# Reordering the third tile's first dense layer around the fourth tile's feature products, with the matching scalar-engine order

A Trainium2 kernel in raw Bass, reviewed for correctness before it was run.

## The reference

~~~python
import numpy as np
import jax
import jax.numpy as jnp
def _softmax(x, axis=-1):
    return jax.nn.softmax(x, axis=axis)
def _gelu(x):
    return jax.nn.gelu(x, approximate=True)
def _silu(x):
    return jax.nn.silu(x)
def _sigmoid(x):
    return jax.nn.sigmoid(x)
def _layernorm(x, axis=-1, eps=1e-05):
    m = jnp.mean(x, axis=axis, keepdims=True)
    v = jnp.var(x, axis=axis, keepdims=True)
    return (x - m) / jnp.sqrt(v + eps)
def _scatter_add(tgt, idx, src, axis=0):
    return tgt.at[idx].add(src)
def _segment_sum(src, seg, n):
    return jax.ops.segment_sum(src, seg, n)
kernel_name = 'mk_dlrm_tower_d1_rec_r8_c0591b'
def setup_inputs(seed: int=0):
    np.random.seed(seed)
    _w = jnp.asarray
    def _rec_inputs():
        import jax
        import jax.numpy as jnp
        _tk = jax.random.key(seed)
        ids = jnp.stack([jax.random.randint(jax.random.fold_in(_tk, 200 + f), (512,), 0, v, jnp.int32) for f, v in enumerate([125000, 1000, 1000, 12500, 1000, 1000, 12500, 1250, 12500, 12500, 12500, 1000, 1250, 1000, 1000, 12500, 1000, 12500, 1250, 12500, 12500, 1250, 1000, 1000, 1000, 1000])], axis=1)
        tbl_0 = 0.05 * jax.random.normal(jax.random.fold_in(_tk, 500 + 0), (125000, 128), jnp.float32)
        tbl_1 = 0.05 * jax.random.normal(jax.random.fold_in(_tk, 500 + 1), (1000, 128), jnp.float32)
        tbl_2 = 0.05 * jax.random.normal(jax.random.fold_in(_tk, 500 + 2), (1000, 128), jnp.float32)
        tbl_3 = 0.05 * jax.random.normal(jax.random.fold_in(_tk, 500 + 3), (12500, 128), jnp.float32)
        tbl_4 = 0.05 * jax.random.normal(jax.random.fold_in(_tk, 500 + 4), (1000, 128), jnp.float32)
        tbl_5 = 0.05 * jax.random.normal(jax.random.fold_in(_tk, 500 + 5), (1000, 128), jnp.float32)
        tbl_6 = 0.05 * jax.random.normal(jax.random.fold_in(_tk, 500 + 6), (12500, 128), jnp.float32)
        tbl_7 = 0.05 * jax.random.normal(jax.random.fold_in(_tk, 500 + 7), (1250, 128), jnp.float32)
        tbl_8 = 0.05 * jax.random.normal(jax.random.fold_in(_tk, 500 + 8), (12500, 128), jnp.float32)
        tbl_9 = 0.05 * jax.random.normal(jax.random.fold_in(_tk, 500 + 9), (12500, 128), jnp.float32)
        tbl_10 = 0.05 * jax.random.normal(jax.random.fold_in(_tk, 500 + 10), (12500, 128), jnp.float32)
        tbl_11 = 0.05 * jax.random.normal(jax.random.fold_in(_tk, 500 + 11), (1000, 128), jnp.float32)
        tbl_12 = 0.05 * jax.random.normal(jax.random.fold_in(_tk, 500 + 12), (1250, 128), jnp.float32)
        tbl_13 = 0.05 * jax.random.normal(jax.random.fold_in(_tk, 500 + 13), (1000, 128), jnp.float32)
        tbl_14 = 0.05 * jax.random.normal(jax.random.fold_in(_tk, 500 + 14), (1000, 128), jnp.float32)
        tbl_15 = 0.05 * jax.random.normal(jax.random.fold_in(_tk, 500 + 15), (12500, 128), jnp.float32)
        tbl_16 = 0.05 * jax.random.normal(jax.random.fold_in(_tk, 500 + 16), (1000, 128), jnp.float32)
        tbl_17 = 0.05 * jax.random.normal(jax.random.fold_in(_tk, 500 + 17), (12500, 128), jnp.float32)
        tbl_18 = 0.05 * jax.random.normal(jax.random.fold_in(_tk, 500 + 18), (1250, 128), jnp.float32)
        tbl_19 = 0.05 * jax.random.normal(jax.random.fold_in(_tk, 500 + 19), (12500, 128), jnp.float32)
        tbl_20 = 0.05 * jax.random.normal(jax.random.fold_in(_tk, 500 + 20), (12500, 128), jnp.float32)
        tbl_21 = 0.05 * jax.random.normal(jax.random.fold_in(_tk, 500 + 21), (1250, 128), jnp.float32)
        tbl_22 = 0.05 * jax.random.normal(jax.random.fold_in(_tk, 500 + 22), (1000, 128), jnp.float32)
        tbl_23 = 0.05 * jax.random.normal(jax.random.fold_in(_tk, 500 + 23), (1000, 128), jnp.float32)
        tbl_24 = 0.05 * jax.random.normal(jax.random.fold_in(_tk, 500 + 24), (1000, 128), jnp.float32)
        tbl_25 = 0.05 * jax.random.normal(jax.random.fold_in(_tk, 500 + 25), (1000, 128), jnp.float32)
        _rk = jax.random.fold_in(_tk, 7)
        r_bottom_output = -0.000520686 + 1.00062 * jax.random.normal(jax.random.fold_in(_rk, 101), (512, 128), jnp.float32)
        W_top1 = 0.0456912 * jax.random.normal(jax.random.fold_in(_tk, 801), (479, 512), jnp.float32)
        W_top2 = 0.0441942 * jax.random.normal(jax.random.fold_in(_tk, 802), (512, 256), jnp.float32)
        W_top3 = 0.0625 * jax.random.normal(jax.random.fold_in(_tk, 803), (256, 1), jnp.float32)
        b_top1 = jnp.zeros((512,), jnp.float32)
        b_top2 = jnp.zeros((256,), jnp.float32)
        return (r_bottom_output, ids, tbl_0, tbl_1, tbl_2, tbl_3, tbl_4, tbl_5, tbl_6, tbl_7, tbl_8, tbl_9, tbl_10, tbl_11, tbl_12, tbl_13, tbl_14, tbl_15, tbl_16, tbl_17, tbl_18, tbl_19, tbl_20, tbl_21, tbl_22, tbl_23, tbl_24, tbl_25, W_top1, b_top1, W_top2, b_top2, W_top3)
    r_bottom_output, ids, tbl_0, tbl_1, tbl_2, tbl_3, tbl_4, tbl_5, tbl_6, tbl_7, tbl_8, tbl_9, tbl_10, tbl_11, tbl_12, tbl_13, tbl_14, tbl_15, tbl_16, tbl_17, tbl_18, tbl_19, tbl_20, tbl_21, tbl_22, tbl_23, tbl_24, tbl_25, W_top1, b_top1, W_top2, b_top2, W_top3 = _rec_inputs()
    def _L0_rec_setup():
        import jax, jax.numpy as jnp
        import numpy as np
        NUM_FEATURES = 27
        _TRIU_I, _TRIU_J = np.triu_indices(NUM_FEATURES, k=1)
        key = jax.random.key(seed)
        k1, k2 = jax.random.split(key)
        bottom_output = jax.random.normal(k1, (2048, 128), dtype=jnp.float32)
        embeddings = jax.random.normal(k2, (2048, 26, 128), dtype=jnp.float32)
        return {'bottom_output': bottom_output, 'embeddings': embeddings}
    _L0_rec_all = _L0_rec_setup()
    _L0_rec_in = {k: v for k, v in _L0_rec_all.items() if k in ()}
    del _L0_rec_all
    return {'r_bottom_output': r_bottom_output, 'ids': ids, 'tbl_0': tbl_0, 'tbl_1': tbl_1, 'tbl_2': tbl_2, 'tbl_3': tbl_3, 'tbl_4': tbl_4, 'tbl_5': tbl_5, 'tbl_6': tbl_6, 'tbl_7': tbl_7, 'tbl_8': tbl_8, 'tbl_9': tbl_9, 'tbl_10': tbl_10, 'tbl_11': tbl_11, 'tbl_12': tbl_12, 'tbl_13': tbl_13, 'tbl_14': tbl_14, 'tbl_15': tbl_15, 'tbl_16': tbl_16, 'tbl_17': tbl_17, 'tbl_18': tbl_18, 'tbl_19': tbl_19, 'tbl_20': tbl_20, 'tbl_21': tbl_21, 'tbl_22': tbl_22, 'tbl_23': tbl_23, 'tbl_24': tbl_24, 'tbl_25': tbl_25, 'W_top1': W_top1, 'b_top1': b_top1, 'W_top2': W_top2, 'b_top2': b_top2, 'W_top3': W_top3}
def reference(r_bottom_output, ids, tbl_0, tbl_1, tbl_2, tbl_3, tbl_4, tbl_5, tbl_6, tbl_7, tbl_8, tbl_9, tbl_10, tbl_11, tbl_12, tbl_13, tbl_14, tbl_15, tbl_16, tbl_17, tbl_18, tbl_19, tbl_20, tbl_21, tbl_22, tbl_23, tbl_24, tbl_25, W_top1, b_top1, W_top2, b_top2, W_top3):
    import jax
    import jax.numpy as jnp
    def _L0_rec_ref(bottom_output, embeddings):
        import jax, jax.numpy as jnp
        import numpy as np
        NUM_FEATURES = 27
        _TRIU_I, _TRIU_J = np.triu_indices(NUM_FEATURES, k=1)
        all_emb = jnp.concatenate([bottom_output[:, None, :], embeddings], axis=1)
        gram = jnp.einsum('bfd,bgd->bfg', all_emb, all_emb)
        return gram[:, _TRIU_I, _TRIU_J]
    e = jnp.stack([tbl_0[ids[:, 0]], tbl_1[ids[:, 1]], tbl_2[ids[:, 2]], tbl_3[ids[:, 3]], tbl_4[ids[:, 4]], tbl_5[ids[:, 5]], tbl_6[ids[:, 6]], tbl_7[ids[:, 7]], tbl_8[ids[:, 8]], tbl_9[ids[:, 9]], tbl_10[ids[:, 10]], tbl_11[ids[:, 11]], tbl_12[ids[:, 12]], tbl_13[ids[:, 13]], tbl_14[ids[:, 14]], tbl_15[ids[:, 15]], tbl_16[ids[:, 16]], tbl_17[ids[:, 17]], tbl_18[ids[:, 18]], tbl_19[ids[:, 19]], tbl_20[ids[:, 20]], tbl_21[ids[:, 21]], tbl_22[ids[:, 22]], tbl_23[ids[:, 23]], tbl_24[ids[:, 24]], tbl_25[ids[:, 25]]], axis=1)
    z = _L0_rec_ref(r_bottom_output, e)
    z = z.reshape(z.shape[0], -1)
    h = jnp.concatenate([z, r_bottom_output], axis=1)
    h = jnp.maximum(h @ W_top1 + b_top1, 0.0)
    h = jnp.maximum(h @ W_top2 + b_top2, 0.0)
    y = h @ W_top3
    return y
_drawn_inputs = setup_inputs
def setup_inputs(seed=0):
    import zlib
    import numpy as np
    out = dict(_drawn_inputs(seed))
    spreads = {'b_top1': (0.0, 0.1), 'b_top2': (0.0, 0.1)}
    factors = {}
    for name, (base, spread) in spreads.items():
        noise = np.random.default_rng([zlib.crc32(name.encode()), seed]).standard_normal(out[name].shape)
        drawn = base * np.exp(spread * noise) if base else spread * noise
        out[name] = jnp.asarray(drawn.astype(out[name].dtype))
    for name, factor in factors.items():
        out[name] = (out[name] * factor).astype(out[name].dtype)
    return out
~~~

## The kernel before

This version passed the check below.

~~~python
import concourse.bass as bass
from concourse import mybir
from contextlib import ExitStack
BATCH, DIM, TABLES = 512, 128, 26
FEATURES = TABLES + 1
SLOTS = 32
TILE = 128
TILES = BATCH // TILE
HID1, HID2 = 512, 256
TURN = 4
STRIPS = 4
STRIP_ITEMS = TILE // STRIPS
BANDS = (FEATURES - 1) // 2
FIRSTS_PER_CHUNK = 9
CHUNKS = FEATURES // FIRSTS_PER_CHUNK
CHUNK_ROWS = FIRSTS_PER_CHUNK * BANDS
BIAS_ROW = CHUNK_ROWS
PICKED = [1, 2, 4, 5, 11, 13, 14, 16, 22, 23, 24, 25]
PICKS = len(PICKED)
WHOLE = PICKS - 2
PARTS = [(i, 0, 2) for i in range(WHOLE)] + [(WHOLE, 0, 1), (WHOLE + 1, 0, 1), (WHOLE, 1, 2), (WHOLE + 1, 1, 2)]
SIDE = 256
COUPLES = PICKS // 2
GATHERED = [f for f in range(TABLES) if f not in PICKED]
ORDER = PICKED + GATHERED
PICK_ROWS = 1000
RPP = BIG_RPP = -(-PICK_ROWS // 128)
BIG_COUPLES = []
RAWS = 3
WARM_UP = 14
NARROW = (0, 1)
ACT_SHARE = {1: 2, 2: 2}
HALF = RPP // 2
FIRST_G = 1 + PICKS
TURNS = [list(range(i, min(i + TURN, FEATURES))) for i in range(FIRST_G, FEATURES, TURN)]
NT = len(TURNS)
def rpp(i):
    return BIG_RPP if i // 2 in BIG_COUPLES else RPP
def leads(i):
    return i in NARROW or i % 2 == 0
def places(i):
    half = rpp(i) // 2
    return list(range(half, rpp(i))) + list(range(1, half)) + [0]
def act_chunks(i):
    return places(i)[rpp(i) - ACT_SHARE.get(i, 1):]
def dve_chunks(i):
    return places(i)[:rpp(i) - ACT_SHARE.get(i, 1)]
def dve_onehots(i):
    return sum(len(dve_chunks(k)) for k in range(i) if leads(k))
def act_onehots(i):
    return sum(len(act_chunks(k)) for k in range(i) if leads(k))
def leader(i):
    return i if leads(i) else i - 1
AFTER_PICK = {2: [(0, 0)], 3: [(0, 1)], 4: [(0, 2)], 5: [(0, 3)], 6: [(1, 0)], 8: [(1, 1)], 9: [(1, 2)]}
TAIL_TURNS = [(1, 3), (2, 0), (2, 1), ("z", 0), (2, 2), (2, 3), ("z", 1), (3, 0), (3, 1), ("z", 2), (3, 2), (3, 3),
              ("z", 3)]
TURN_ORDER = [rows for i in range(PICKS) for rows in AFTER_PICK.get(i, [])] + TAIL_TURNS
PLACE = {what: n for n, what in enumerate(TURN_ORDER)}
BY_ACT = [n < len(TURN_ORDER) - len(TAIL_TURNS) for n in range(len(TURN_ORDER))]
COPIES = [BY_ACT[:n + 1].count(BY_ACT[n]) for n in range(len(TURN_ORDER))]
def dlrm_tower(nc, bottom_turned, ids, picked_ids, picked, tables, w1, w2, b2, w3, out):
    f32, f32r, i32 = mybir.dt.float32, mybir.dt.float32r, mybir.dt.int32
    ALU, ACT = mybir.AluOpType, mybir.ActivationFunctionType
    with ExitStack() as ctx:
        def sb(name, shape, dt=f32):
            return ctx.enter_context(nc.sbuf_tensor(name, shape, dt))
        def ps(name, shape):
            return ctx.enter_context(nc.psum_tensor(name, shape, f32))
        def sem(name):
            return ctx.enter_context(nc.semaphore(name))
        ids_all = sb("ids_all", [128, TILES, TABLES], i32)
        ids_wide = [sb(f"ids_wide{i}", [128, 2, BATCH], i32) for i in range(2)]
        row_int = sb("row_int", [128, RPP], i32)
        row_of = sb("row_of", [128, RPP])
        minus_row = sb("minus_row", [128, RPP])
        distance = sb("distance", [128, 2, BATCH])
        table_raw = [sb(f"table_raw{i}", [128, RPP, DIM]) for i in range(RAWS)]
        table_hi = [sb(f"table_hi{i}", [128, RPP, DIM], f32r) for i in range(2)]
        table_lo = [sb(f"table_lo{i}", [128, RPP, DIM], f32r) for i in range(2)]
        onehot = [sb(f"onehot{i}", [128, RPP, 2, BATCH], f32r) for i in range(2)]
        bottom_t = sb("bottom_t", [128, BATCH])
        rows = [sb(f"rows{i}", [128, FEATURES - FIRST_G, DIM]) for i in range(2)]
        features = sb("features", [128, BATCH // 2, FEATURES, 2])
        grams = sb("grams", [128, FEATURES - 1 + BANDS, SLOTS])
        bands = [sb(f"bands{i}", [128, CHUNKS, CHUNK_ROWS]) for i in range(2)]
        pairs = [sb(f"pairs{i}", [128, CHUNKS, TILE]) for i in range(2)]
        ident = sb("ident", [128, 128])
        w1_sb = sb("w1_sb", [128, CHUNKS + 1, HID1])
        w2_sb = sb("w2_sb", [128, HID1 // 128, HID2])
        b2_sb = sb("b2_sb", [128, HID2 // 128])
        w3_sb = sb("w3_sb", [128, HID2 // 128])
        h1 = sb("h1", [128, HID1 // 128, TILE])
        h2 = sb("h2", [128, HID2 // 128, TILE])
        y_sb = distance[0:1, 0, :]
        turn_ps = [ps(f"turn_ps{i}", [128, TURN, TILE]) for i in range(2)]
        prod_ps = [ps(f"prod_ps{i}", [128, STRIP_ITEMS, SLOTS]) for i in range(2)]
        mlp_ps = [ps(f"mlp_ps{i}", [128, 4, TILE]) for i in range(2)]
        pick_ps = mlp_ps
        def first_row(i):
            return 0
        def compared(i, c):
            if i in NARROW:
                return onehot[i // 2 % 2][:, c, i % 2, :]
            return onehot[i // 2 % 2][:, c, :, :]
        def onehot_of(i, c):
            return compared(i, c) if i in NARROW else compared(i, c)[:, i % 2, :]
        def ids_of(i):
            return ids_wide[i // 2 % 2][:, i % 2, :] if i in NARROW else ids_wide[i // 2 % 2][:]
        def distance_of(i):
            return distance[:, i % 2, :] if i in NARROW else distance[:]
        ids_in = sem("ids_in")
        first_wide_in = sem("first_wide_in")
        wide_in = [sem(f"wide_in{i}") for i in range(2)]
        first_half_in = sem("first_half_in")
        first_hi_ready = sem("first_hi_ready")
        first_lo_ready = sem("first_lo_ready")
        table_in = [sem(f"table_in{i}") for i in range(RAWS)]
        bottom_in = sem("bottom_in")
        w1_in = sem("w1_in")
        mlp_in = sem("mlp_in")
        rows_in = [[sem(f"rows_in{i}_{g}") for g in range(NT)] for i in range(2)]
        ident_zero = sem("ident_zero")
        ident_ready = sem("ident_ready")
        row_int_ready = sem("row_int_ready")
        row_of_ready = sem("row_of_ready")
        minus_row_ready = sem("minus_row_ready")
        distance_ready = sem("distance_ready")
        onehot_act = sem("onehot_act")
        hi_ready = sem("hi_ready")
        lo_ready = sem("lo_ready")
        onehot_ready = sem("onehot_ready")
        picked_done = sem("picked_done")
        picks_ready = sem("picks_ready")
        fills_ready = sem("fills_ready")
        warm_ready = sem("warm_ready")
        bottom_ready = sem("bottom_ready")
        turned = sem("turned")
        turn_dve = sem("turn_dve")
        turn_act = sem("turn_act")
        prods_done = sem("prods_done")
        grams_ready = sem("grams_ready")
        bands_ready = sem("bands_ready")
        h1_done = sem("h1_done")
        h1_ready = sem("h1_ready")
        h2_done = sem("h2_done")
        h2_ready = sem("h2_ready")
        y_done = sem("y_done")
        y_ready = sem("y_ready")
        out_done = sem("out_done")
        block = ctx.enter_context(nc.Block())
        @block.sync
        def _(sp):
            sp.dma_start(ids_all[:], ids).then_inc(ids_in, 16)
            sp.dma_start(table_raw[0][:, HALF:RPP, :], picked[0][:, HALF:RPP, :]).then_inc(first_half_in, 16)
            sp.dma_start(table_raw[0][:, 0:HALF, :], picked[0][:, 0:HALF, :]).then_inc(table_in[0], 16)
            sp.dma_start(ids_wide[0][:, 1, :], picked_ids[0][1].partition_broadcast(128)).then_inc(wide_in[0], 16)
            for i in range(1, PICKS):
                j = (i + 1) // 2
                if i % 2 == 1 and 2 <= j < COUPLES:
                    sp.wait_ge(onehot_ready, dve_onehots(2 * j - 2))
                    sp.wait_ge(distance_ready, act_onehots(2 * j - 2))
                    sp.dma_start(ids_wide[j % 2][:], picked_ids[j].partition_broadcast(128)).then_inc(wide_in[j % 2], 16)
                if i >= RAWS:
                    sp.wait_ge(lo_ready, i - RAWS + 1)
                    sp.wait_ge(hi_ready, i - RAWS + 1)
                sp.dma_start(table_raw[i % RAWS][:, 0:rpp(i), :], picked[i]).then_inc(table_in[i % RAWS], 16)
                if i == 1:
                    sp.dma_start(ids_wide[1][:], picked_ids[1].partition_broadcast(128)).then_inc(wide_in[1], 16)
                if i == 5:
                    sp.dma_start(bottom_t[:], bottom_turned).then_inc(bottom_in, 16)
            for c in range(CHUNKS + 1):
                sp.dma_start(w1_sb[:, c, :], w1[128 * c:128 * c + 128, :]).then_inc(w1_in, 16)
            sp.dma_start(w2_sb[:], w2.rearrange("(c p) n -> p c n", p=128)).then_inc(mlp_in, 16)
            sp.dma_start(b2_sb[:], b2).then_inc(mlp_in, 16)
            sp.dma_start(w3_sb[:], w3).then_inc(mlp_in, 16)
            sp.wait_ge(y_ready, TILES)
            sp.dma_start(out.rearrange("b n -> n b"), y_sb).then_inc(out_done, 16)
            sp.wait_ge(out_done, 16)
        @block.gpsimd
        def _(pool):
            nc.gpsimd.iota(row_int[:], pattern=[[1, RPP]], base=0, channel_multiplier=RPP).then_inc(row_int_ready, 1)
            nc.gpsimd.memset(ident[:], 0.0).then_inc(ident_zero, 1)
            pool.wait_ge(ident_zero, 1)
            nc.gpsimd.affine_select(out=ident[:], in_=ident[:], compare_op=ALU.not_equal, fill=1.0, base=0,
                                    pattern=[[-1, 128]], channel_multiplier=1).then_inc(ident_ready, 1)
            pool.wait_ge(ids_in, 16)
            for t in range(TILES):
                for g, turn in enumerate(TURNS):
                    if t >= 2:
                        pool.wait_ge(turned, PLACE[(t - 2, g)] + 1)
                    for slot in turn:
                        table = ORDER[slot - 1]
                        nc.gpsimd.indirect_dma_start(
                            out=rows[t % 2][:, slot - FIRST_G, :], out_offset=None, in_=tables[table],
                            in_offset=bass.IndirectOffsetOnAxis(ap=ids_all[:, t, table:table + 1], axis=0),
                        ).then_inc(rows_in[t % 2][g], 16)
        def copy_turned(engine_copy, n):
            what, part = TURN_ORDER[n]
            if what == "z":
                return engine_copy(pairs[part % 2][0:CHUNK_ROWS, :, :], turn_ps[n % 2][0:CHUNK_ROWS, 0:CHUNKS, :])
            slots = TURNS[part]
            dst = features[:, bass.ts(what, TILE // 2), slots[0]:slots[-1] + 1, :].rearrange("p b f i -> p f b i")
            return engine_copy(dst, turn_ps[n % 2][:, 0:len(slots), :].rearrange("p f (b i) -> p f b i", i=2))
        @block.vector
        def _(dve):
            def low_half(i, begin, end):
                return nc.vector.tensor_tensor(table_lo[i % 2][:, begin:end, :], table_raw[i % RAWS][:, begin:end, :],
                                               table_hi[i % 2][:, begin:end, :].bitcast(f32), ALU.subtract)
            def pick_operands(i):
                j = i // 2
                if i == 0:
                    dve.wait_ge(first_wide_in, 16)
                elif leads(i):
                    dve.wait_ge(wide_in[j % 2], 16 * (j // 2 + 1))
                if i % 2 == 0 and j >= 2:
                    dve.wait_ge(picked_done, 2 * (j - 1))
                if leads(i):
                    for c in dve_chunks(i):
                        nc.vector.tensor_scalar(compared(i, c), ids_of(i), row_of[:, first_row(i) + c:first_row(i) + c + 1],
                                                None, ALU.is_equal).then_inc(onehot_ready, 1)
                if i == 0:
                    dve.wait_ge(first_half_in, 16)
                    dve.wait_ge(first_hi_ready, 1)
                    low_half(0, HALF, RPP).then_inc(first_lo_ready, 1)
                dve.wait_ge(table_in[i % RAWS], 16 * (i // RAWS + 1))
                dve.wait_ge(hi_ready, i + 1)
                if i >= 2:
                    dve.wait_ge(picked_done, i - 1)
                low_half(i, 0, HALF if i == 0 else rpp(i)).then_inc(lo_ready, 1)
            def turn_out(n):
                dve.wait_ge(turned, n + 1)
                copy_turned(nc.vector.tensor_copy, n).then_inc(turn_dve, 1)
            def grams_out(t):
                dve.wait_ge(prods_done, t + 1)
                by_second = prod_ps[t % 2][:].rearrange("p m c -> p c m")
                if t >= 1:
                    dve.wait_ge(bands_ready, 2 * t)
                nc.vector.transpose(grams[:, 0:FEATURES - 1, :], by_second[:, 1:FEATURES, :]
                                    ).then_inc(grams_ready, 1)
                nc.vector.transpose(grams[:, FEATURES - 1:, :], by_second[:, 0:BANDS, :]
                                    ).then_inc(grams_ready, 1)
            nc.vector.memset(h1[:, 0, :], 0.0).then_inc(warm_ready, 1)
            dve.wait_ge(row_int_ready, 1)
            nc.vector.tensor_copy(row_of[:], row_int[:]).then_inc(row_of_ready, 1)
            for i in range(2):
                nc.vector.memset(pairs[i][96:128, :, :], 1.0).then_inc(fills_ready, 1)
                nc.vector.memset(prod_ps[i][:], 0.0).then_inc(fills_ready, 1)
            dve.wait_ge(row_of_ready, 1)
            for i in range(PICKS):
                pick_operands(i)
            dve.wait_ge(fills_ready, 4)
            turn_out(PLACE[(1, 3)])
            grams_out(0)
            turn_out(PLACE[(2, 0)])
            turn_out(PLACE[(2, 1)])
            turn_out(PLACE[("z", 0)])
            grams_out(1)
            turn_out(PLACE[(2, 2)])
            turn_out(PLACE[(2, 3)])
            turn_out(PLACE[("z", 1)])
            grams_out(2)
            turn_out(PLACE[(3, 0)])
            turn_out(PLACE[(3, 1)])
            turn_out(PLACE[("z", 2)])
            turn_out(PLACE[(3, 2)])
            turn_out(PLACE[(3, 3)])
            grams_out(3)
            turn_out(PLACE[("z", 3)])
        @block.scalar
        def _(act):
            def ids_distance(i, n):
                j = i // 2
                if n == 0:
                    if i == 0:
                        act.wait_ge(first_wide_in, 16)
                    else:
                        act.wait_ge(wide_in[j % 2], 16 * (j // 2 + 1))
                if i >= 2 or n >= 1:
                    act.wait_ge(onehot_act, act_onehots(i) + n)
                row = first_row(i) + act_chunks(i)[n]
                nc.scalar.activation(distance_of(i), ids_of(i), ACT.Abs, bias=minus_row[:, row:row + 1]
                                     ).then_inc(distance_ready, 1)
            def near_onehots(i, n):
                act.wait_ge(distance_ready, act_onehots(i) + n + 1)
                if n == 0 and i >= 4:
                    act.wait_ge(picked_done, 2 * (i // 2 - 1))
                nc.scalar.activation(compared(i, act_chunks(i)[n]), distance_of(i), ACT.Relu, bias=1.0, scale=-4.0
                                     ).then_inc(onehot_act, 1)
            def table_high(i):
                if i == 0:
                    act.wait_ge(first_half_in, 16)
                    nc.scalar.copy(table_hi[0][:, HALF:RPP, :], table_raw[0][:, HALF:RPP, :]
                                   ).then_inc(first_hi_ready, 1)
                act.wait_ge(table_in[i % RAWS], 16 * (i // RAWS + 1))
                if i >= 2:
                    act.wait_ge(picked_done, i - 1)
                end = HALF if i == 0 else rpp(i)
                nc.scalar.copy(table_hi[i % 2][:, 0:end, :], table_raw[i % RAWS][:, 0:end, :]).then_inc(hi_ready, 1)
            def operands(i):
                if leads(i):
                    ids_distance(i, 0)
                table_high(i)
                if leads(i):
                    near_onehots(i, 0)
                    for n in range(1, len(act_chunks(i))):
                        ids_distance(i, n)
                        near_onehots(i, n)
            def pick_out(part):
                i, begin, end = PARTS[part]
                act.wait_ge(picked_done, part + 1)
                nc.scalar.copy(features[:, SIDE // 2 * begin:SIDE // 2 * end, 1 + i, :],
                               pick_ps[i % 2][:, 2 * begin:2 * end, :].rearrange("p a (b i) -> p (a b) i", i=2)
                               ).then_inc(picks_ready, 1)
            def turn_out(n):
                act.wait_ge(turned, n + 1)
                copy_turned(nc.scalar.copy, n).then_inc(turn_act, 1)
            def bands_out(t):
                gram = grams[:]
                for half, (begin, end) in enumerate(((0, 1), (1, CHUNKS))):
                    act.wait_ge(grams_ready, 2 * t + half + 1)
                    band = bass.AP(gram.tensor, gram.offset + (SLOTS + 1) * FIRSTS_PER_CHUNK * begin,
                                   [gram.ap[0], [SLOTS + 1, FIRSTS_PER_CHUNK * (end - begin)], [SLOTS, BANDS]])
                    nc.scalar.copy(bands[t % 2][:, begin:end, :].rearrange("p q (f d) -> p (q f) d", d=BANDS), band
                                   ).then_inc(bands_ready, 1)
            def h1_out(t, bank):
                act.wait_ge(h1_done, 2 * t + (1 - bank) + 1)
                nc.scalar.activation(h1[:, 2 * bank:2 * bank + 2, :], mlp_ps[bank][:, 0:2, :], ACT.Relu
                                     ).then_inc(h1_ready, 1)
            def h2_out(t, bank):
                act.wait_ge(h2_done, 2 * t + (1 - bank) + 1)
                nc.scalar.activation(h2[:, bank, :], mlp_ps[bank][:, 2, :], ACT.Relu, bias=b2_sb[:, bank:bank + 1]
                                     ).then_inc(h2_ready, 1)
            def y_out(t):
                act.wait_ge(y_done, t + 1)
                nc.scalar.copy(y_sb[:, bass.ts(t, TILE)], mlp_ps[0][0:1, 3, :]).then_inc(y_ready, 1)
            act.dma_start(ids_wide[0][:, 0, :], picked_ids[0][0].partition_broadcast(128)).then_inc(first_wide_in, 16)
            act.wait_ge(row_int_ready, 1)
            nc.scalar.activation(minus_row[:], row_int[:], ACT.Copy, scale=-1.0).then_inc(minus_row_ready, 1)
            act.wait_ge(minus_row_ready, 1)
            for i in range(PICKS):
                operands(i)
                if i == 6:
                    act.wait_ge(bottom_in, 16)
                    nc.scalar.copy(features[:, :, 0, :], bottom_t[:].rearrange("p (b i) -> p b i", i=2)).then_inc(bottom_ready, 1)
                for rows_of in AFTER_PICK.get(i - 2, []):
                    turn_out(PLACE[rows_of])
                if 1 <= i:
                    pick_out(i - 1)
            pick_out(WHOLE + 1)
            pick_out(WHOLE + 2)
            act.wait_ge(fills_ready, 4)
            act.wait_ge(mlp_in, 48)
            act.wait_ge(onehot_act, act_onehots(PICKS))
            bands_out(0)
            pick_out(WHOLE + 3)
            bands_out(1)
            h1_out(0, 1)
            h1_out(0, 0)
            h2_out(0, 1)
            h2_out(0, 0)
            y_out(0)
            bands_out(2)
            h1_out(1, 1)
            h1_out(1, 0)
            h2_out(1, 1)
            h2_out(1, 0)
            y_out(1)
            bands_out(3)
            h1_out(2, 1)
            h1_out(2, 0)
            h2_out(2, 1)
            h2_out(2, 0)
            y_out(2)
            h1_out(3, 1)
            h1_out(3, 0)
            h2_out(3, 1)
            h2_out(3, 0)
            y_out(3)
        @block.tensor
        def _(pe):
            def acc(i, begin, end):
                return pick_ps[i % 2][:, 2 * begin:2 * end, :].rearrange("p a b -> p (a b)")
            def pick_high(part):
                i, begin, end = PARTS[part]
                if i == 0:
                    pe.wait_ge(first_hi_ready, 1)
                elif begin == 0:
                    pe.wait_ge(hi_ready, i + 1)
                if part >= 2:
                    pe.wait_ge(picks_ready, part - 1)
                for n, c in enumerate(places(i)):
                    if i == 0 and n == HALF:
                        pe.wait_ge(hi_ready, 1)
                    if begin == 0 and leads(i) and c in dve_chunks(i):
                        pe.wait_ge(onehot_ready, dve_onehots(i) + n + 1)
                    elif begin == 0 and leads(i):
                        pe.wait_ge(onehot_act, act_onehots(i) + act_chunks(i).index(c) + 1)
                    nc.tensor.matmul(acc(i, begin, end), table_hi[i % 2][:, c, :], onehot_of(i, c)[:, SIDE * begin:SIDE * end],
                                     start=(n == 0), stop=False, skip_group_check=True)
            def pick_low(part):
                i, begin, end = PARTS[part]
                if i == 0:
                    pe.wait_ge(first_lo_ready, 1)
                elif begin == 0:
                    pe.wait_ge(lo_ready, i + 1)
                for n, c in enumerate(places(i)):
                    if i == 0 and n == HALF:
                        pe.wait_ge(lo_ready, 1)
                    last = nc.tensor.matmul(acc(i, begin, end), table_lo[i % 2][:, c, :], onehot_of(i, c)[:, SIDE * begin:SIDE * end],
                                            start=False, stop=(n == RPP - 1), skip_group_check=True)
                last.then_inc(picked_done, 1)
            def copied(n):
                pe.wait_ge(turn_act if BY_ACT[n] else turn_dve, COPIES[n])
            def turn_bank_free(n):
                if n >= 2:
                    copied(n - 2)
            def turn(t, g):
                n = PLACE[(t, g)]
                pe.wait_ge(rows_in[t % 2][g], 16 * len(TURNS[g]) * (t // 2 + 1))
                turn_bank_free(n)
                for i, slot in enumerate(TURNS[g]):
                    last = nc.tensor.transpose(turn_ps[n % 2][:, i, :], rows[t % 2][:, slot - FIRST_G, :], ident[:])
                last.then_inc(turned, 1)
            def products(t, half):
                if half == 0:
                    for g in range(NT):
                        copied(PLACE[(t, g)])
                    if t >= 2:
                        pe.wait_ge(grams_ready, 2 * (t - 1))
                for m in range(STRIP_ITEMS // 2 * half, STRIP_ITEMS // 2 * (half + 1)):
                    for s in range(STRIPS):
                        b = TILE * t + STRIP_ITEMS * s + m
                        item = features[:, b // 2, :, b % 2]
                        last = nc.tensor.matmul(prod_ps[t % 2][32 * s:32 * s + FEATURES, m, 0:FEATURES],
                                                item, item, start=True, stop=True)
                if half == 1:
                    last.then_inc(prods_done, 1)
            def pairs_turn(t):
                n = PLACE[("z", t)]
                turn_bank_free(n)
                for q in range(CHUNKS):
                    if q < 2:
                        pe.wait_ge(bands_ready, 2 * t + q + 1)
                    last = nc.tensor.transpose(turn_ps[n % 2][0:CHUNK_ROWS, q, :], bands[t % 2][:, q, :], ident[:])
                last.then_inc(turned, 1)
            def layer1_units(t, n, c, start, stop):
                rhs = bottom_t[:, bass.ts(t, TILE)] if c == CHUNKS else pairs[t % 2][:, c, :]
                return nc.tensor.matmul(mlp_ps[n // 2][:, n % 2, :], w1_sb[:, c, 128 * n:128 * n + 128], rhs,
                                        start=start, stop=stop, skip_group_check=True)
            def layer1(t, bank):
                if bank == 1 and t >= 1:
                    pe.wait_ge(h2_ready, 2 * t - 1)
                elif t >= 1:
                    pe.wait_ge(y_ready, t)
                for n in (2 * bank, 2 * bank + 1):
                    layer1_units(t, n, CHUNKS, n % 2 == 0, False)
                if bank == 1 and t >= 1:
                    layer3(t - 1)
                if bank == 1:
                    copied(PLACE[("z", t)])
                for n in (2 * bank, 2 * bank + 1):
                    for c in range(CHUNKS):
                        last = layer1_units(t, n, c, False, c == CHUNKS - 1)
                last.then_inc(h1_done, 1)
            def layer2(t):
                for m in (1, 0):
                    for n, c in enumerate((2, 3, 0, 1)):
                        if m == 1 and n % 2 == 0:
                            pe.wait_ge(h1_ready, 2 * t + n // 2 + 1)
                        last = nc.tensor.matmul(mlp_ps[m][:, 2, :], w2_sb[:, c, 128 * m:128 * m + 128], h1[:, c, :],
                                                start=(n == 0), stop=(n == 3))
                    last.then_inc(h2_done, 1)
            def layer3(t):
                for n, m in enumerate((1, 0)):
                    pe.wait_ge(h2_ready, 2 * t + 2)
                    last = nc.tensor.matmul(mlp_ps[0][0:1, 3, :], w3_sb[:, m:m + 1], h2[:, m, :],
                                            start=(n == 0), stop=(n == 1))
                last.then_inc(y_done, 1)
            pe.wait_ge(warm_ready, 1)
            for _ in range(WARM_UP):
                nc.tensor.matmul(turn_ps[0][:, 0, :], h1[:, 0, :], h1[:, 0, :], start=True, stop=True)
            for i in range(WHOLE):
                pick_high(i)
                pick_low(i)
                for rows_of in AFTER_PICK.get(i, []):
                    if rows_of == (0, 0):
                        pe.wait_ge(ident_ready, 1)
                    turn(*rows_of)
            pick_high(WHOLE)
            pick_low(WHOLE)
            turn(1, 3)
            pick_high(WHOLE + 1)
            pick_low(WHOLE + 1)
            pick_high(WHOLE + 2)
            pe.wait_ge(fills_ready, 4)
            pe.wait_ge(bottom_ready, 1)
            pe.wait_ge(picks_ready, WHOLE + 2)
            products(0, 0)
            pick_low(WHOLE + 2)
            products(0, 1)
            turn(2, 0)
            pick_high(WHOLE + 3)
            products(1, 0)
            turn(2, 1)
            pick_low(WHOLE + 3)
            pairs_turn(0)
            products(1, 1)
            turn(2, 2)
            turn(2, 3)
            pe.wait_ge(w1_in, 16 * (CHUNKS + 1))
            pe.wait_ge(mlp_in, 48)
            pe.wait_ge(picks_ready, WHOLE + 4)
            layer1(0, 1)
            layer1(0, 0)
            products(2, 0)
            pairs_turn(1)
            layer2(0)
            products(2, 1)
            turn(3, 0)
            layer1(1, 1)
            layer1(1, 0)
            turn(3, 1)
            pairs_turn(2)
            layer2(1)
            layer1(2, 1)
            turn(3, 2)
            turn(3, 3)
            layer1(2, 0)
            products(3, 0)
            products(3, 1)
            layer2(2)
            pairs_turn(3)
            layer1(3, 1)
            layer1(3, 0)
            layer2(3)
            layer3(3)
_GATHERED = [f"tbl_{f}" for f in GATHERED]
def kernel(**inputs):
    import numpy as _np
    import concourse.bacc as _bacc
    from concourse import mybir as _mybir
    from concourse.bass_utils import run_bass_kernel_spmd as _run
    arrays = {n: _np.ascontiguousarray(inputs[n]) for n in ["W_top2"] + _GATHERED}
    arrays["bottom_turned"] = _np.ascontiguousarray(_np.asarray(inputs["r_bottom_output"]).T)
    for n in ("b_top2", "W_top3"):
        arrays[n] = _np.ascontiguousarray(_np.asarray(inputs[n]).reshape(HID2 // 128, 128).T)
    ids = _np.asarray(inputs["ids"])
    arrays["picked_ids"] = _np.ascontiguousarray(ids[:, PICKED].T).reshape(COUPLES, 2, BATCH)
    picked = _np.zeros((PICKS, 128 * RPP, DIM), _np.float32)
    for i, f in enumerate(PICKED):
        picked[i, :PICK_ROWS] = _np.asarray(inputs[f"tbl_{f}"])
    arrays["picked"] = picked.reshape(PICKS, 128, RPP, DIM)
    arrays["ids"] = _np.ascontiguousarray(ids.reshape(TILES, TILE, TABLES).transpose(1, 0, 2))
    w = _np.asarray(inputs["W_top1"])
    w1 = _np.zeros(((CHUNKS + 1) * 128, HID1), w.dtype)
    pair_row = _np.zeros((FEATURES, FEATURES), _np.int64)
    first, second = _np.triu_indices(FEATURES, k=1)
    pair_row[first, second] = pair_row[second, first] = _np.arange(len(first))
    feature = _np.array([0] + [1 + f for f in ORDER])
    one = _np.repeat(_np.arange(FEATURES), BANDS)
    other = (one + 1 + _np.tile(_np.arange(BANDS), FEATURES)) % FEATURES
    for q in range(CHUNKS):
        part = slice(CHUNK_ROWS * q, CHUNK_ROWS * (q + 1))
        w1[128 * q:128 * q + CHUNK_ROWS] = w[pair_row[feature[one[part]], feature[other[part]]]]
    w1[BIAS_ROW] = _np.asarray(inputs["b_top1"])
    w1[128 * CHUNKS:] = w[len(first):]
    arrays["W_top1"] = w1
    nc = _bacc.Bacc("TRN2", target_bir_lowering=False, num_devices=1)
    ap = {n: nc.dram_tensor(f"in_{n}_dram", a.shape, _mybir.dt.from_np(a.dtype), kind="ExternalInput").ap()
          for n, a in arrays.items()}
    out = nc.dram_tensor("out_0_dram", (BATCH, 1), _mybir.dt.float32, kind="ExternalOutput").ap()
    dlrm_tower(nc, ap["bottom_turned"], ap["ids"], ap["picked_ids"], ap["picked"],
               {f: ap[f"tbl_{f}"] for f in GATHERED}, ap["W_top1"], ap["W_top2"],
               ap["b_top2"], ap["W_top3"], out)
    r = _run(nc, [{f"in_{n}_dram": a for n, a in arrays.items()}], core_ids=[0])
    return r.results[0]["out_0_dram"]
~~~

## The change

The tail of the tower is rescheduled so that the tensor engine has independent work between the two halves of the fourth tile's pairwise products. `layer1` is split into `layer1_begin` (waits, bottom-feature matmuls and the previous tile's `layer3`) and `layer1_pairs` (the accumulation over the pair chunks for one output block). For tile 2, bank 0, the second block runs between `products(3, 0)` and `products(3, 1)`. The scalar engine evacuates both `h1` banks of tile 2 before it takes the bands of tile 3, so `layer2(2)` can start sooner.

~~~diff
--- before.py
+++ after.py
@@ -364,11 +364,11 @@
             h1_out(1, 0)
             h2_out(1, 1)
             h2_out(1, 0)
             y_out(1)
-            bands_out(3)
             h1_out(2, 1)
             h1_out(2, 0)
+            bands_out(3)
             h2_out(2, 1)
             h2_out(2, 0)
             y_out(2)
             h1_out(3, 1)
@@ -446,9 +446,9 @@
             def layer1_units(t, n, c, start, stop):
                 rhs = bottom_t[:, bass.ts(t, TILE)] if c == CHUNKS else pairs[t % 2][:, c, :]
                 return nc.tensor.matmul(mlp_ps[n // 2][:, n % 2, :], w1_sb[:, c, 128 * n:128 * n + 128], rhs,
                                         start=start, stop=stop, skip_group_check=True)
-            def layer1(t, bank):
+            def layer1_begin(t, bank):
                 if bank == 1 and t >= 1:
                     pe.wait_ge(h2_ready, 2 * t - 1)
                 elif t >= 1:
                     pe.wait_ge(y_ready, t)
@@ -457,12 +457,17 @@
                 if bank == 1 and t >= 1:
                     layer3(t - 1)
                 if bank == 1:
                     copied(PLACE[("z", t)])
-                for n in (2 * bank, 2 * bank + 1):
-                    for c in range(CHUNKS):
-                        last = layer1_units(t, n, c, False, c == CHUNKS - 1)
-                last.then_inc(h1_done, 1)
+            def layer1_pairs(t, n):
+                for c in range(CHUNKS):
+                    last = layer1_units(t, n, c, False, c == CHUNKS - 1)
+                if n % 2 == 1:
+                    last.then_inc(h1_done, 1)
+            def layer1(t, bank):
+                layer1_begin(t, bank)
+                layer1_pairs(t, 2 * bank)
+                layer1_pairs(t, 2 * bank + 1)
             def layer2(t):
                 for m in (1, 0):
                     for n, c in enumerate((2, 3, 0, 1)):
                         if m == 1 and n % 2 == 0:
@@ -524,10 +529,12 @@
             layer2(1)
             layer1(2, 1)
             turn(3, 2)
             turn(3, 3)
-            layer1(2, 0)
+            layer1_begin(2, 0)
+            layer1_pairs(2, 0)
             products(3, 0)
+            layer1_pairs(2, 1)
             products(3, 1)
             layer2(2)
             pairs_turn(3)
             layer1(3, 1)
~~~

## The check

The check is the build for the chip, then a run in the instruction-level simulator with its race detector on. The run must end, and the outputs must be finite and agree with the reference within bounds. The ways it can end:

A. it passes
B. a data race: two accesses to the same memory (SBUF, PSUM or DRAM) that nothing orders, a PSUM bank conflict among them
C. a semaphore race: a wait that different increments can meet, or an increment or clear that is not ordered with a wait and can change what the wait sees
D. deadlock or hang: instructions wait on each other for ever, whether the build finds the cycle, the simulator stops, or the run times out
E. NaN or inf turns up in an output or on the way
F. wrong values: finite, but they differ from the reference by more than the check allows
G. a read of memory that was never written or still holds another tile's data, or an access out of bounds
H. the build refuses the kernel: no space, an operand or instruction that the hardware rules do not allow, or a check of the builder such as low-precision accumulation
I. the chip stops the program with an error

## The review, before the run

**Deadlock is the first risk, since two queues were reordered.**
- PE now runs `turn(3, 3)`, `layer1_begin(2, 0)`, `layer1_pairs(2, 0)`, `products(3, 0)`, `layer1_pairs(2, 1)`, `products(3, 1)`, `layer2(2)`, `pairs_turn(3)`.
- ACT runs `y_out(1)`, `h1_out(2, 1)`, `h1_out(2, 0)`, `bands_out(3)`, `h2_out(2, 1)`.
- `layer1_begin(2, 0)` waits `y_ready >= 2`. `y_out(1)` needs `y_done` 2, which `layer3(1)` inside `layer1(2, 1)` supplies earlier on PE.
- `products(3, 0)` needs `turn_dve` up to 12 (place 18, seven ACT turns before the tail) and `grams_ready >= 4`. DVE reaches `turn_out` of (3, 3) with `prods_done` 3 and `bands_ready` 4 behind it. Both come from earlier work.
- `h1_out(2, 0)` needs `h1_done` 6, which now arrives after `products(3, 0)`. Nothing before that point on PE or DVE needs `bands_out(3)`.
- `bands_out(3)` needs `grams_ready` 7 and 8. `grams_out(3)` needs `prods_done` 4 and `bands_ready` 6. The former follows `products(3, 1)`, which waits on nothing later in ACT; the latter is `bands_out(2)`.
- `layer2(2)` needs `h1_ready` 5 and 6, both ahead of `bands_out(3)`. `pairs_turn(3)` needs `bands_ready` 7 and 8, and ACT does not need `h2_done` before giving them. There is no cycle.

**Counts.** `layer1_pairs` increments only `if n % 2 == 1`, so `layer1(t, 1)` increments at n=3 and `layer1(t, 0)` at n=1. The split call `layer1_pairs(2, 1)` means t=2, n=1, and brings `h1_done` from 5 to 6. The total stays 8. `h1_out` waits 2t+1 for bank 1 and 2t+2 for bank 0, which matches. `h1_done` is raised only by PE, in order.

**The open accumulation in `mlp_ps[0]` deserves the least trust.** `layer1_begin(2, 0)` starts n=0 with `start=True` and n=1 with `start=False`, so n=1 overwrites cleared bits. `products(3, 0)` then issues many `start=True` matmuls before n=1 finishes.
- By the Trainium skill's PSUM page, a start clears bits only in its own 2 KiB bank and written quadrants.
- `prod_ps` is 32×32 fp32, or 4 KiB, so two banks each. With two `turn_ps` and two `mlp_ps` banks the total is exactly eight, and none is shared.
- `layer3(1)`, which does start in bank 0, runs in `layer1(2, 1)`, before the new opening. `layer3(2)` runs in `layer1(3, 1)`, after `h2_ready` 6.
- The old code already kept a pick accumulation open across `products(0, 0)`, and the layer 1 matmuls pass `skip_group_check=True`.

**PSUM bank sharing between engines.** During the longer opening ACT may read `mlp_ps[1]` in `h1_out(2, 1)`, while PE writes `mlp_ps[0]` and `prod_ps[1]`. PE returns to `mlp_ps[1]` only in `layer2(2)`, after `h1_ready` 5, and layer 2 writes `mlp_ps[0]` only after `h1_ready` 6. `layer1_begin(3, 1)` waits `h2_ready` 5.

**Reused SBUF.**
- `h1`: `h1_out(2, 1)` overwrites what `layer2(1)` read; `h1_done` 5 is raised after it on PE. Safe.
- `h2`: `h2_out(2, 1)` waits `h2_done` 5, after `layer3(1)`. Safe.
- `pairs[0]`: read by the delayed n=1 block. Its next writer would be a tile 4, which does not exist; `("z", 3)` writes `pairs[1]`, last read by `layer1(1, 0)`. Safe.
- `bands[1]`: `bands_out(3)` is ordered after `pairs_turn(1)` through `prods_done` 4 and `grams_ready` 7. Safe.
- `grams`: `grams_out(3)` still waits `bands_ready` 6. Safe.
- `prod_ps[1]`: `products(3, 0)` waits `grams_ready` 4, both transposes of tile 1. Safe.

**Order of turns.** `TURN_ORDER` is unchanged and PE still issues places 17, 18 and 19 in that order, so bank parity and copy counts hold.

**Operands and numerics.** Shapes, dtypes and the summing order within each block are unchanged. `layer3` is called in a closure after its definition.

Chances: A 95%, B 1.5%, C 0.5%, D 1.5%, E 0.2%, F 0.6%, G 0.2%, H 0.4%, I 0.1%.

Forecast: A

## The result

The version passed the check. It also gave the right result on a Trainium2 chip.

## An earlier try

An earlier version of this change failed with a data race:

~~~text
PsumBankConflict: PSUM bank conflict (core 0): PE WRITE(mlp_ps0) and the earlier Activation READ(mlp_ps0) both use PSUM bank 6, partitions 0-31, and nothing orders them: the earlier instruction is Activation instruction #61 and engine PE is only synchronized with Activation instructions through #60. Two engines may not access one 2048-byte PSUM bank within the same 32-partition quadrant at the same time, reads included and whether or not their bytes overlap (here partitions 0-127 on Activation and 0-127 on PE): the bank is one single-ported RAM per partition and the hardware does not arbitrate. On trn2 the NEFF runs to completion and NRT reports TRAINIUM_NC_ERROR_TYPE_PSUM_COLLISION (NRT_EXEC_COMPLETED_WITH_ERR, code 1004), a colliding read can return corrupted data and a colliding Activation or DVE write is mostly dropped; measured for every pairing of a PE write, an Activation read or write and a DVE read or write in one block, clean across quadrants and across banks. Order the two with a semaphore wait, or put them on different banks. (neuron-cc's scheduler fences such pairs, in a pass concourse does not run; Tile serializes the accesses to each PSUM bank.)
[cut]
~~~

From that version to this one:

~~~diff
--- before.py
+++ after.py
@@ -468,17 +468,16 @@
                 layer1_pairs(t, 2 * bank)
                 layer1_pairs(t, 2 * bank + 1)
             def layer2(t):
-                for half in range(2):
-                    pe.wait_ge(h1_ready, 2 * t + half + 1)
-                    for m in (1, 0):
-                        for c in (2 - 2 * half, 3 - 2 * half):
-                            last = nc.tensor.matmul(mlp_ps[m][:, 2, :], w2_sb[:, c, 128 * m:128 * m + 128], h1[:, c, :],
-                                                    start=(c == 2), stop=(c == 1), skip_group_check=True)
-                        if half == 1:
-                            last.then_inc(h2_done, 1)
+                for m in (1, 0):
+                    for n, c in enumerate((2, 3, 0, 1)):
+                        if m == 1 and n % 2 == 0:
+                            pe.wait_ge(h1_ready, 2 * t + n // 2 + 1)
+                        last = nc.tensor.matmul(mlp_ps[m][:, 2, :], w2_sb[:, c, 128 * m:128 * m + 128], h1[:, c, :],
+                                                start=(n == 0), stop=(n == 3))
+                    last.then_inc(h2_done, 1)
             def layer3(t):
                 for n, m in enumerate((1, 0)):
-                    pe.wait_ge(h2_ready, 2 * t + n + 1)
+                    pe.wait_ge(h2_ready, 2 * t + 2)
                     last = nc.tensor.matmul(mlp_ps[0][0:1, 3, :], w3_sb[:, m:m + 1], h2[:, m, :],
                                             start=(n == 0), stop=(n == 1))
                 last.then_inc(y_done, 1)
~~~

## Which parts matter

Each of these was run through the same check:

- the change without its part at lines 368 to 371 (from `bands_out(3)`) of the kernel before: passed the check

## Why

**The second-layer waits.** The earlier try pins this place down. Its `layer2` waited for `h1_ready` 2t+1 and then wrote both banks:

- The loop was `for m in (1, 0)`, with the `c` = 2 and 3 matmuls. Value 2t+1 covers only `h1_out(t, 1)`, which reads `mlp_ps[1]`. The `m` = 0 matmuls then wrote `mlp_ps[0]` while `h1_out(t, 0)` could still be reading it.
- The message fits this. Both sides span partitions 0-127, which rules out `layer3`, whose output is `mlp_ps[0][0:1, 3, :]`.
- Count the scalar engine's first DMA, `minus_row`, 50 instructions in the `PICKS` loop, two picks, two bands, one pick and two bands, each from 1. Then `h1_out(0, 1)` is #60 and `h1_out(0, 0)` is #61, the two numbers printed. How the tool counts is not stated, so this is a match and not a proof.
- On that count the conflict was in tile 0, outside the tile 2 reordering.

The version that passed finishes `m` = 1 first. Its second wait, `pe.wait_ge(h1_ready, 2 * t + n // 2 + 1)` at `n` = 2, reaches 2t+2 before any `m` = 0 matmul. `layer3` likewise waits for `2 * t + 2` before writing the bank that `h2_out(t, 0)` reads. The earlier wait of `2 * t + n + 1` lacked that cover, by reading; the message does not report it.

**The signal for the split blocks.** `h1_out(2, 0)` reads blocks 0 and 1 of `mlp_ps[0]` after `h1_done` 6. `if n % 2 == 1:` puts that increment on block 1, which PE now issues after `products(3, 0)`. Had block 0 carried it, the scalar engine could have read the bank while PE wrote block 1, the same kind of conflict (not run).

**The open accumulation.** `layer1_begin(2, 0)` starts both blocks with one clearing matmul, and block 1 stays unfinished across `products(3, 0)`. `turn_ps` takes two banks, `prod_ps` four and `mlp_ps` two. In that order of allocation `mlp_ps[0]` is bank 6, as the message says, and `prod_ps[1]` is banks 4 and 5. The products' `start=True` therefore clears nothing in bank 6. `layer3(1)`, which does start in that bank, runs earlier, in `layer1(2, 1)`. A `layer3` placed between the two blocks would have cleared the bits in its quadrant, partitions 0-31, and made block 1 overwrite its partial sum there (not run).

**The read of `pairs[0]`.** The delayed block has no wait of its own. `copied(PLACE[("z", t)])` in `layer1(2, 1)` stands earlier on PE and covers it.

**Deadlock.** On PE, `layer1_pairs(2, 1)` and `products(3, 1)` stand before `layer2(2)` and `pairs_turn(3)`. On the scalar engine, `h1_out(2, 0)` stands before `bands_out(3)`. So `h1_done` 6 and `prods_done` 4 both come from PE work placed before any PE wait on `h1_ready` 5 or `bands_ready` 7. Putting `pairs_turn(3)` ahead of `layer1_pairs(2, 1)` would close a cycle: PE would wait for the bands while the scalar engine waited for `h1_done` 6 (not run).

**What the runs settle.** Without the scalar-engine move the kernel also passed, so the move is not needed to pass the check. The move alone was not run. No run shows timings, so the gain in overlap is unsettled.

## On a chip

The result states that this version also gave the right result on a Trainium2 chip, so the simulator pass was borne out there. How many chip runs were made is not shown. The Trainium skill's page "PSUM — Partial Sum Buffer" says that the hardware neither arbitrates bank collisions nor guards the accumulation bits, so across timings the kernel relies on the waits in the code and on the order in which PE issues its matmuls.

## The review in hindsight

The forecast was right. The deciding step was "PE returns to `mlp_ps[1]` only in `layer2(2)`, after `h1_ready` 5, and layer 2 writes `mlp_ps[0]` only after `h1_ready` 6". It checks each bank against the reader of that bank, which is the ordering the earlier try lacked for `mlp_ps[0]`.

The place it trusted least, the open accumulation in `mlp_ps[0]`, was closed with a bank count that agrees with the bank number in the earlier message.

One small gap remains. For `pairs[0]` it looked only for a later overwrite ("Its next writer would be a tile 4, which does not exist"). It did not name what makes the data present before the delayed read, namely `copied(PLACE[("z", t)])` inside the earlier `layer1(2, 1)`.

## What to carry to other kernels

When matmuls that read one shared operand but write several PSUM banks are regrouped, check each written bank against every earlier access to that bank by another engine. A wait that makes the operand ready may not cover the bank.

When an accumulation is split so that other work runs inside it, confirm that the completion increment sits on the last matmul of the last block. Also confirm that nothing in between starts a group in the same bank.

When two in-order queues are both reordered, check that each signal is produced ahead of any wait that depends on it.
